# A change to a kernel

A Trainium2 kernel in raw Bass. Each change is traced through the code before it is run; then its result is given, and at the end why.

## The inputs

The reference program's inputs, by name, type and shape:

~~~text
x: float32 [32, 128, 512]
ctx_512: float32 [32, 128, 128]
g_xattn: float32 [1]
g_ffn: float32 [1]
L0_ffn_Wr: float32 [512, 7]
L0_ffn_br: float32 [7]
L0_ffn_gate_bias: float32 [7]
L0_ffn_Wup: float32 [7, 512, 512]
L0_ffn_bup: float32 [7, 512]
L0_ffn_Wgate: float32 [7, 512, 512]
L0_ffn_bgate: float32 [7, 512]
L0_ffn_Wdown: float32 [7, 512, 512]
L0_ffn_bdown: float32 [7, 512]
L0_ffn_Wsu: float32 [512, 512]
L0_ffn_bsu: float32 [512]
L0_ffn_Wsg: float32 [512, 512]
L0_ffn_bsg: float32 [512]
L0_ffn_Wsd: float32 [512, 512]
L0_ffn_bsd: float32 [512]
~~~

## The kernel

This version passes the check below. Parts that the changes do not touch are left out, as marked.

~~~python
import concourse.bass as bass
from concourse import mybir
from contextlib import ExitStack
import numpy as np
F32 = mybir.dt.float32
F16 = mybir.dt.float16
I32 = mybir.dt.int32
ALU = mybir.AluOpType
ACT = mybir.ActivationFunctionType
AX = mybir.AxisListType
P = 128
NB = 32
HID = 512
KT = HID // P
CTX = 128
NH = 32
NKV = 8
D = HID // NH
UNITS = 4
HPU = NH // UNITS
BLK = NH // 2
E_R = 7
E_ALL = 8
TT = 256
# ... lines 25 to 31 stand in the diff
N_TILES = SLOT_TILES + SH_TILES
SH_B0 = SH_A + SLOT_TILES
R_COLS = SLOT_TILES * TT // P
EARLY = NB * SH_A // SH_TILES
HOT_TILES = SH_A - 4
MID = NB * P // 2
XC = 8
ROOTS = (0, 1)
def need(eng, sem, value):
    if isinstance(value, int) and value <= 0:
        return
    eng.wait_ge(sem, value)
def program(nc, a, out):
    ctx = ExitStack()
    phase = ExitStack()
    with ctx:
# ... lines 48 to 51 left out
        wsc = nc.dram_tensor("wsc", (E_ALL * KT, 3, P, 2 * HID), F16, kind="Internal").ap()
        xnd = nc.dram_tensor("xnd", (NB * P, 2 * HID), F16, kind="Internal").ap()
        ysl = nc.dram_tensor("ysl", (SH_B0 * TT, HID), F32, kind="Internal").ap()
        X = sb("X", [P, NB, HID], F32)
        id16 = sb("id16", [P, P], F16)
        id32 = sb("id32", [P, P], F32)
        tri = sb("tri", [P, P], F16)
        one16 = sb("one16", [P, P], F16)
# ... lines 60 to 63 left out
        ln = sb("ln", [P, 6, NB], F32)
# ... lines 65 to 69 left out
        wrs = sb("wrs", [P, 2, KT, E_R], F16)
# ... lines 71 to 78 left out
        lane = sb("lane", [P, P], F16)
# ... lines 80 to 83 left out
        msum = sb("msum", [P, NB, 8], F16)
# ... lines 85 to 92 left out
        with ExitStack() as second:
            def sm(name, shape, dt):
                return sb(name, shape, dt, second)
            x2n = sm("x2n", [P, 4, HID], F32)
            xhl = sm("xhl", [P, 4, 2, HID], F16)
            xhT = sm("xhT", [P, 2, 2 * KT, P], F16)
# ... lines 99 to 105 left out
        with ExitStack() as third:
            row1h = sb("row1h", [P, 2, NB, P], F16, third)
            col1h = sb("col1h", [P, 2, NB, R_COLS], F16, third)
        yg = sb("yg", [P, 4, 2, HID], F32)
        ys = sb("ys", [P, 2, HID], F32)
        ob = sb("ob", [P, 4, HID], F32)
# ... lines 112 to 124 stand in the diff
        rec = sa("rec", [P, 2, NH // 2], F32)
        att = sa("att", [P, 2, HID], F32)
        wst = sa("wst", [P, 2, 3, HID], F32)
        whl = sa("whl", [P, 2, 3, 2, HID], F16)
        phase.close()
        wb = sb("wb", [P, 2, 3, KT, 2, HID], F16)
        bb = sb("bb", [P, 2, 2, KT], F32)
        bd = sb("bd", [P, 2, HID], F32)
        xs = sb("xs", [P, 2, 2, 2 * HID], F16)
        xT = sb("xT", [P, 2, 2, KT, TT], F16)
        u32 = sb("u32", [P, 2, KT, TT], F32)
        uhl = sb("uhl", [P, 2, KT, TT], F16)
        sl = sb("sl", [P, KT, TT], F32)
        g32 = sb("g32", [P, KT, TT], F32)
        ghl = sb("ghl", [P, 2, KT, TT], F16)
        yb = sb("yb", [P, 2, 2, HID], F32)
# ... lines 141 to 147 stand in the diff
                  "rt_mask rt_cnt rt_sel rt_exp lg_read rnk_read hot_ready idT idx_ready phaseC "
                  "xt_done xTa_ready xTv_ready l1_done l2_done l3_done u_ready uh_ready ul_ready s_ready g_ready gh_ready gl_ready y_ready "
                  "ix_ready sct_ready cx shared_in").split():
            S[n] = sem(n)
        neg_in = [sem(f"neg_in{j}") for j in range(2)]
        x_in = [sem(f"x_in{c}") for c in range(XC)]
        c_in = [sem(f"c_in{c}") for c in range(2)]
        w_in = [sem(f"w_in{j}") for j in range(2)]
# ... lines 156 to 165 left out
        added = [sem(f"added{j}") for j in range(2)]
        o_out = [sem(f"o_out{j}") for j in range(2)]
        block = ctx.enter_context(nc.Block())
        Mb, Tb = PS[0], PS[1]
# ... lines 170 to 179 stand in the diff
            body(0, 1, 1)
            with eng.Fori(0, (NB - 4) // 4) as i:
                for k in range(4):
                    body(2 * i + 1 + k // 2, k % 2, (k + 2) % 4)
            body(NB // 2 - 1, 0, NB % 4 + 2)
            body(NB // 2 - 1, 1, NB % 4 + 3)
        def follow(half, par, quad, n):
            b = par + n
            if isinstance(half, int) and 2 * half + b >= NB:
                return None
            return half + b // 2, b % 2, (quad + n) % 4
        def number(half, par):
            return 2 * half + par
        def loads(half):
            if isinstance(half, int):
                return min(max(1, half - SH_A // 2 + 2), SLOT_TILES // 2 + 2)
            return half - SH_A // 2 + 2
        def tokens(half, shared=None):
            if shared is None:
# ... lines 199 to 201 left out
            late = isinstance(half, int) and half < SH_A // 2 or shared == "early"
# ... lines 203 to 215 left out
        def _(sp):
            def load_w(b, par):
                sp.dma_start(wst[:, par, :, :], a["wall"][b]).then_inc(w_in[par], 16)
            xv = a["x"].rearrange("b p d -> p b d")
            n = NB // XC
            ctxv = a["ctx"].rearrange("b t d -> t b d")
            def load_rows(cs):
                for c in cs:
                    sp.dma_start(X[:, c * n:(c + 1) * n, :], xv[:, c * n:(c + 1) * n, :]).then_inc(x_in[c], 16)
            load_rows([0])
            sp.dma_start(C[:, 0:n, :], ctxv[:, 0:n, :]).then_inc(c_in[0], 16)
            load_w(0, 0)
            load_w(1, 1)
            sp.dma_start(gts[:, 0:1], a["g_xattn"].unsqueeze(0).to_broadcast([P, 1])).then_inc(S["const_in"], 16)
            sp.dma_start(gts[:, 1:2], a["g_ffn"].unsqueeze(0).to_broadcast([P, 1])).then_inc(S["const_in"], 16)
            sp.dma_start(brb[:, :], a["br"].unsqueeze(0).to_broadcast([P, E_R])).then_inc(S["const_in"], 16)
# ... lines 232 to 241 stand in the diff
                sp.dma_start(wsc[bass.ds(b, 1)].rearrange("o l p r -> (o p) l r"),
# ... lines 243 to 261 stand in the diff
            def other(i):
                return {"cond": sp.value_load(chg[0:1, bass.ds(i, 1)], min_val=0, max_val=1)}
            def load_layer(l, e, par, cond):
                sp.dma_start(wb[:, par, l, :, :, :].rearrange("p k h c -> p k (h c)"),
                             wsc.rearrange("(e k) l p r -> e l p k r", k=KT)[bass.ds(e, 1), l].rearrange("o p k r -> (o p) k r"), **cond).then_inc(wl_in[l][par], 16)
            def load_bias(e, par, cond):
                sp.dma_start(bb[:, par, :, :].rearrange("p l k -> p (l k)"),
                             a["bcol"][bass.ds(e, 1)].rearrange("o p r -> (o p) r"), **cond).then_inc(bi_in[par], 16)
                sp.dma_start(bd[:, par, :], a["bdown"][bass.ds(e, 1), :].to_broadcast([P, HID]), **cond).then_inc(bi_in[par], 16)
            def store_y(i, par):
                sp.wait_ge(S["y_ready"], 2 * i + 2)
                sp.dma_start(ysl[bass.ds(i * TT, TT), :].rearrange("(t p) c -> p t c", p=P), yb[:, par, :, :]).then_inc(y_out[par], 16)
            def load_x(i, par, b):
                need(sp, S["xt_done"], 2 * i - 2)
                for t in range(2):
                    sp.dma_start(xs[:, par, t, :], xnd[bass.ds((b + t) * P, P), :]).then_inc(xs_in[par], 16)
# ... lines 278 to 282 left out
            def store_x2(i):
                for r in range(4):
                    sp.wait_ge(S["x2l_ready"], 4 * i + r + 1)
                    sp.dma_start(xnd[bass.ds((4 * i + r) * P, P), :], xhl[:, r, :, :].rearrange("p h c -> p (h c)")).then_inc(x2_out[r], 16)
# ... lines 287 to 338 left out
            def early_row(n, par):
                need(sp, S["shared_in"], 2 * n + par - 1)
                sp.dma_start(ys[:, par, :], ysl[bass.ds((2 * n + par) * P, P), :]).then_inc(ys_in[par], 16)
# ... lines 342 to 353 left out
            def put(n, par):
                sp.wait_ge(added[par], 2 * n + 2)
                sp.dma_start(out[bass.ds(4 * n + 2 * par, 2)].rearrange("b p c -> p b c"), ob[:, 2 * par:2 * par + 2, :]).then_inc(o_out[par], 16)
# ... lines 357 to 371 left out
        def _(g):
# ... lines 373 to 378 left out
            link(g.memset(id32[:, :], 0.0))
            link(g.memset(one16[:, :], 1.0))
            g.affine_select(out=id32[:, :], in_=id32[:, :], compare_op=ALU.not_equal, fill=1.0, base=0,
                            pattern=[[-1, P]], channel_multiplier=1).then_inc(S["id_ready"], 1)
            g.wait_ge(S["id_ready"], 2)
            g.tensor_copy(id16[:, :], id32[:, :]).then_inc(S["id_ready"], 1)
# ... lines 385 to 445 stand in the diff
                for k in range(4):
                    g.wait_ge(S["x2n_ready"], 4 * i + k + 1)
                    g.wait_ge(S["x2h_ready"], 4 * i + k + 1)
                    g.tensor_tensor(xhl[:, k, 1, :], x2n[:, k, :], xhl[:, k, 0, :], ALU.subtract).then_inc(S["x2l_ready"], 1)
# ... lines 450 to 455 left out
            def gather(i, par):
                g.wait_ge(S["xt_done"], 2 * i - 2)
                g.nop(nofuse=True)
                g.tensor_copy(ixr[:, par, :], idx[:, bass.ds(2 * (i - SH_A), 2)]).then_inc(S["ix_ready"], 1)
                g.wait_ge(S["ix_ready"], i - SH_A + 1)
                g.nop(nofuse=True)
                for t in range(2):
                    g.indirect_dma_start(out=xs[:, par, t, :], out_offset=None, in_=xnd,
                                         in_offset=bass.IndirectOffsetOnAxis(ap=ixr[:, par, t:t + 1], axis=0)).then_inc(xg_in[par], 16)
# ... lines 465 to 469 left out
            def fetch(n):
                for par in range(2):
                    if not isinstance(n, int):
                        g.wait_ge(added[par], 2 * n)
                        g.nop(nofuse=True)
                    g.tensor_copy(ixf[:, 2 * par:2 * par + 2, :], pos[:, bass.ds(4 * n + 2 * par, 2), :]).then_inc(S["ix_ready"], 1)
                    g.wait_ge(S["ix_ready"], SLOT_TILES + 2 * n + par + 1)
                    g.nop(nofuse=True)
                    for k in range(2):
                        for t in range(2):
                            slot = 2 * par + t
                            g.indirect_dma_start(out=yg[:, slot, k, :], out_offset=None, in_=ysl,
                                                 in_offset=bass.IndirectOffsetOnAxis(ap=ixf[:, slot, k:k + 1], axis=0)).then_inc(yg_in[par], 16)
# ... lines 483 to 486 left out
        def _(act):
            act.wait_ge(S["const_in"], 64)
            act.activation(tg[:, :], gts[:, :], ACT.Tanh).then_inc(S["tanh_done"], 1)
            act.wait_ge(S["id_ready"], 1)
            def root1(n, bs):
# ... lines 492 to 508 stand in the diff
                for odd in range(2):
                    act.wait_ge(S["t_done"], 2 * n + odd + 1)
                    act.activation(Pt[:, u, odd * 4:odd * 4 + 4, :].rearrange("p h s -> p (h s)"), Tb[:, odd, :], ACT.Exp,
                                   scale=float(D) ** -0.5).then_inc(S["exp_done"], 1)
            def evac_o(half, par, hf):
                b = 2 * half + par
                act.wait_ge(S["pv_done"], 2 * b + hf + 1)
                need(act, S["otr_done"], 2 * b + hf - 1)
                act.activation(oT[:, hf, :], AT, ACT.Copy).then_inc(S["oT_ready"], 1)
            def weights_hi(half, par):
                b = 2 * half + par
                act.wait_ge(S["w64_ready"], b + 1)
# ... lines 521 to 551 stand in the diff
                act.wait_ge(S["var2"], n)
                act.activation(ln2[:, 2, bs], mv2[:, bs, 1], ACT.Sqrt, bias=eps[:, 0:1]).then_inc(S["std2"], 1)
            root2(1, slice(0, NB - 1))
            act.wait_ge(S["ln2_ready"], 1)
            def norm2(i, first):
                for k in range(4):
# ... lines 558 to 561 left out
                    act.activation(xhl[:, k, 0, :], X[:, bass.ds(b, 1), :].rearrange("p o c -> p (o c)"),
                                   ACT.Identity, bias=ln2[:, 1, bass.ds(b, 1)], scale=ln2[:, 0, bass.ds(b, 1)]).then_inc(S["x2h_ready"], 1)
            norm2(0, True)
            root2(2, slice(NB - 1, NB))
# ... lines 566 to 568 left out
            def evac_x(i, par):
                act.wait_ge(S["xt_done"], 2 * i + 1)
                need(act, S["l1_done"], 2 * i - 2)
                act.activation(xT[:, par, :, :, 0:P], PS[3][:, 0, :].bitcast(F16).rearrange("p (h k c) -> p h k c", h=2, k=KT),
                               ACT.Copy).then_inc(S["xTa_ready"], 1)
            def up_out(i, par, n_loads):
                for hf in range(2):
                    act.wait_ge(S["l1_done"], 2 * i + hf + 1)
                    if hf == 0:
                        act.wait_ge(bi_in[par], 32 * n_loads)
                        need(act, S["g_ready"], 2 * i - 2)
                    for m in range(2 * hf, 2 * hf + 2):
                        ins = act.activation(u32[:, par, m, :], PS[0][:, hf, bass.ds((m % 2) * TT, TT)], ACT.Identity,
                                             bias=bb[:, par, 0, m:m + 1], scale=1.0 / WS)
                    ins.then_inc(S["u_ready"], 1)
            def gate_out(i, par):
                for hf in range(2):
                    act.wait_ge(S["l2_done"], 2 * i + hf + 1)
                    need(act, S["g_ready"], 2 * i - 1 + hf)
                    for m in range(2 * hf, 2 * hf + 2):
                        ins = act.activation(sl[:, m, :], PS[1][:, hf, bass.ds((m % 2) * TT, TT)], ACT.Silu,
                                             bias=bb[:, par, 1, m:m + 1], scale=1.0 / WS)
# ... lines 591 to 608 left out
        def _(v):
            cv = [0]
            def link(ins):
                cv[0] += 1
                ins.then_inc(S["chain"], 1)
                v.wait_ge(S["chain"], cv[0])
            n = NB // XC
            def stats1(c):
                v.wait_ge(x_in[c], 16)
                for b in range(c * n, (c + 1) * n):
                    ins = v.bn_stats(st1[:, b, :], X[:, b, :])
# ... lines 620 to 623 left out
            def rstd(mv, t, bs):
                link(v.reciprocal(t[:, 3, bs], t[:, 2, bs]))
                link(v.tensor_scalar(t[:, 4, bs], mv[:, bs, 1], EPS, None, ALU.add))
                link(v.tensor_tensor(t[:, 4, bs], t[:, 4, bs], t[:, 3, bs], ALU.mult))
                link(v.tensor_tensor(t[:, 4, bs], t[:, 4, bs], t[:, 3, bs], ALU.mult))
                link(v.tensor_scalar(t[:, 4, bs], t[:, 4, bs], -0.5, 1.5, ALU.mult, ALU.add))
                link(v.tensor_tensor(t[:, 0, bs], t[:, 4, bs], t[:, 3, bs], ALU.mult))
                return v.scalar_tensor_tensor(out=t[:, 1, bs], in0=mv[:, bs, 0], scalar=-1.0, in1=t[:, 0, bs], op0=ALU.mult, op1=ALU.mult)
# ... lines 632 to 634 left out
            rstd(mv1, ln, slice(0, n)).then_inc(S["ln1_ready"], 1)
            v.wait_ge(S["ln1_ready"], 1)
            v.wait_ge(S["tanh_done"], 1)
            def late_stats1(part):
                for c in ((1, 2, 3), (4, 5, 6, 7))[part]:
                    ins = stats1(c)
                    if c < XC - 1:
                        link(ins)
                if part == 1:
                    ins.then_inc(S["var1"], 1)
                    v.wait_ge(S["var1"], 2)
                    v.wait_ge(S["std1"], 2)
                    rstd(mv1, ln, slice(n, NB)).then_inc(S["ln1_ready"], 1)
# ... lines 648 to 673 stand in the diff
                v.wait_ge(S["negx_done"], 2 * b + pair + 1)
                need(v, neg_in[pair], 16 * b)
                v.tensor_copy(negT[:, pair, :], NT).then_inc(S["negT_ready"], 1)
            def normalise(half, par, hf):
                b = 2 * half + par
                v.wait_ge(S["otr_done"], 2 * b + hf + 1)
                v.reciprocal(rec[:, hf, :], Obv[:, :, D]).then_inc(S["rec_done"], 1)
                v.wait_ge(S["rec_done"], 2 * b + hf + 1)
                need(v, S["x1_ready"], b - 1)
                v.scalar_tensor_tensor(out=att[:, par, hf * 256:(hf + 1) * 256].rearrange("p (h d) -> p h d", d=D), in0=Obv[:, :, 0:D],
                                       scalar=tg[:, 0:1], in1=rec[:, hf, :].unsqueeze(2).to_broadcast([P, NH // 2, D]),
                                       op0=ALU.mult, op1=ALU.mult).then_inc(S["att_ready"], 1)
            def stats2(half, par):
                b = 2 * half + par
# ... lines 688 to 736 stand in the diff
                for b in range(bs.start, bs.stop):
                    ins = v.bn_aggr(mv2[:, b, :], st2[:, b, :])
                ins.then_inc(S["var2"], 1)
                v.wait_ge(S["std2"], n)
                v.wait_ge(S["var2"], n)
# ... lines 742 to 747 stand in the diff
                v.tensor_scalar(x2n[:, k, :], X[:, bass.ds(b, 1), :].rearrange("p o c -> p (o c)"), ln2[:, 0, bass.ds(b, 1)],
                                ln2[:, 1, bass.ds(b, 1)], ALU.mult, ALU.add).then_inc(S["x2n_ready"], 1)
            def evac_x2(b, k):
                v.wait_ge(S["t2_done"], b + 1)
                need(v, S["gate_done"], b - 1)
                v.tensor_copy(xhT[:, k % 2, :, :], Rb16[k % 2]).then_inc(S["x2T_ready"], 1)
# ... lines 754 to 756 left out
            stats2(NB // 2 - 1, 1)
            stats_to(2, slice(NB - 1, NB))
            v.wait_ge(S["whi_ready"], NB)
            v.wait_ge(S["wlo_ready"], NB - 1)
            v.tensor_tensor(whl[:, 1, :, 1, :], wst[:, 1, :, :], whl[:, 1, :, 0, :], ALU.subtract).then_inc(S["wlo_ready"], 1)
# ... lines 762 to 770 left out
            def over_b(ap):
                return ap.unsqueeze(1).to_broadcast([P, NB, ap.shape[-1]])
            def over_e(ap):
                return ap.unsqueeze(2).to_broadcast([P, NB, 8])
            def logits():
# ... lines 776 to 778 left out
                v.scalar_tensor_tensor(out=gate[:, :, 0:E_R], in0=LG[:, :, 0:E_R], scalar=1.0 / WS, in1=over_b(brb[:, :]),
                                            op0=ALU.mult, op1=ALU.add).then_inc(S["lg_read"], 1)
                v.wait_ge(S["lg_read"], 1)
                link(v.tensor_tensor(bia[:, :, 0:E_R], gate[:, :, 0:E_R], over_b(gbb[:, :]), ALU.add))
            def choose():
# ... lines 784 to 794 left out
                v.tensor_tensor(msum[:, :, :], oh[:, 0, :, :], oh[:, 1, :, :], ALU.add).then_inc(S["rt_mask"], 1)
                link(v.tensor_tensor(mx[:, :], sel[:, 0, :], sel[:, 1, :], ALU.max))
                v.tensor_tensor(sel[:, :, :], sel[:, :, :], mx[:, :].unsqueeze(1).to_broadcast([P, 2, NB]), ALU.subtract).then_inc(S["rt_sel"], 1)
            def place():
# ... lines 799 to 814 left out
                ends, nxt, s = 1, 2, 1
                while s < 8:
                    link(v.tensor_copy(e8[:, nxt, 0:s], e8[:, ends, 0:s]))
                    link(v.tensor_tensor(e8[:, nxt, s:8], e8[:, ends, s:8], e8[:, ends, 0:8 - s], ALU.add))
                    ends, nxt, s = nxt, nxt + 1, 2 * s
# ... lines 820 to 857 left out
            def evac_x(i, par):
                v.wait_ge(S["xt_done"], 2 * i + 2)
                need(v, S["l1_done"], 2 * i - 2)
                v.tensor_copy(xT[:, par, :, :, P:TT], PS[3][:, 1, :].bitcast(F16).rearrange("p (h k c) -> p h k c", h=2, k=KT)).then_inc(S["xTv_ready"], 1)
            def split_u(i, par):
                for hf in range(2):
# ... lines 864 to 868 left out
                    v.tensor_tensor(uhl[:, 1, ms, :], u32[:, par, ms, :], uhl[:, 0, ms, :], ALU.subtract).then_inc(S["ul_ready"], 1)
            def gating(i, par):
                for hf in range(2):
                    ms = slice(2 * hf, 2 * hf + 2)
                    v.wait_ge(S["s_ready"], 2 * i + hf + 1)
                    v.tensor_tensor(g32[:, ms, :], sl[:, ms, :], u32[:, par, ms, :], ALU.mult).then_inc(S["g_ready"], 1)
# ... lines 875 to 878 left out
                    v.tensor_tensor(ghl[:, 1, ms, :], g32[:, ms, :], ghl[:, 0, ms, :], ALU.subtract).then_inc(S["gl_ready"], 1)
            def down_out(i, par, stored):
                for t in range(2):
# ... lines 882 to 884 left out
                    v.scalar_tensor_tensor(out=yb[:, par, t, :], in0=PS[2][:, t, :], scalar=1.0 / WS, in1=bd[:, par, :],
                                           op0=ALU.mult, op1=ALU.add).then_inc(S["y_ready"], 1)
            def add_shared(b, y):
                xv = X[:, bass.ds(b, 1), :].rearrange("p o c -> p (o c)")
                v.scalar_tensor_tensor(out=xv, in0=y, scalar=tg[:, 1:2], in1=xv, op0=ALU.mult, op1=ALU.add).then_inc(S["shared_in"], 1)
            def add_routed(n, par):
                for k in range(2):
                    for t in range(2):
# ... lines 893 to 905 left out
                        v.scalar_tensor_tensor(out=res, in0=yg[:, slot, k, :], scalar=prb[:, k, bass.ds(b, 1)], in1=xv,
                                               op0=ALU.mult, op1=ALU.add).then_inc(done, 1)
# ... lines 908 to 911 left out
            def tile(half, par, stored, early=None, late=None, hots=None):
# ... lines 913 to 926 left out
                if early is not None:
# ... lines 928 to 932 left out
                if late is not None:
# ... lines 934 to 947 left out
            v.tensor_scalar(idx[:, :], PS[2][:, 0, 0:R_COLS], float(MID), None, ALU.add).then_inc(S["idx_ready"], 1)
# ... lines 949 to 961 left out
            for par in range(2):
                tile(N_TILES // 2 - 1, par, SH_B0 // 2, late=N_TILES - 2 + par - SH_B0)
            add_routed(NB // 4 - 1, 1)
# ... lines 965 to 1076 stand in the diff
            tr_o(NB // 2 - 1, 1, 1)
            def tr_x2(b, k):
                pe.wait_ge(S["x2l_ready"], b + 1)
                need(pe, S["x2T_ready"], b - 1)
                for n in range(2 * KT):
                    ins = pe.transpose(Rb16[k % 2][:, n, :], xhl[:, k, n // KT, (n % KT) * P:(n % KT + 1) * P], id16[:, :])
                ins.then_inc(S["t2_done"], 1)
            def gates(b, k):
                pe.wait_ge(S["x2T_ready"], b + 1)
                terms = [(xh, wh, kt) for xh, wh in ((0, 0), (0, 1), (1, 0)) for kt in range(KT)]
                for n, (xh, wh, kt) in enumerate(terms):
                    ins = pe.matmul(PS[0][:, 0, bass.ds(b * 8, E_R)], xhT[:, k % 2, xh * KT + kt, :], wrs[:, wh, kt, :],
                                    start=(n == 0), stop=(n == len(terms) - 1))
                ins.then_inc(S["gate_done"], 1)
            pe.wait_ge(S["qT1_ready"], NB)
            pe.wait_ge(S["qT0_ready"], NB)
            pe.wait_ge(S["wrs_ready"], 2)
            pe.wait_ge(S["max_done"], 2 * UNITS * NB)
# ... lines 1095 to 1104 left out
            pe.wait_ge(S["exp_done"], 2 * UNITS * NB)
            pe.wait_ge(S["att_ready"], 2 * NB)
# ... lines 1107 to 1201 left out
~~~

## The check

Each version is built for the chip and then run in the instruction-level simulator with its race detector on. The run must end, and the outputs must be finite and agree with the reference within bounds. A version can fail by a data race, a semaphore race, a deadlock, NaN or inf, wrong values, a read of memory that it has not written, or a refusal by the build. The simulator fills memory that was never written with NaN and refuses most reads of bytes that still belong to an earlier tile.

## Change 1, to the kernel above

~~~diff
--- before.py
+++ after.py
@@ -25,7 +25,9 @@
 EPS = 1e-5
 WS = 64.0
 BIG = 3.0e38
-VW = 2 * D
+STRIP = 2 * D
+VW = STRIP
+HPG = NH // NKV
 SLOT_TILES = NB * P * 2 // TT + E_R - 1
 SH_TILES = NB * P // TT
 SH_A = SH_TILES // 2
@@ -112,13 +114,11 @@
         def sa(name, shape, dt):
             return sb(name, shape, dt, phase)
         C = sa("C", [P, NB, NKV * D], F32)
-        xn32 = sa("xn32", [P, 2, HID], F32)
-        qcat = sa("qcat", [P, 2, NH, 4, D], F16)
-        kcat = sa("kcat", [P, 4, NKV, 2, 4, D], F16)
-        qT = sa("qT", [P, 2, BLK, P], F16)
-        kT = sa("kT", [P, 2, NKV, P], F16)
-        negm = sa("negm", [P, 2, 2, BLK // 2], F16)
-        negT = sa("negT", [BLK, 2, P], F16)
+        qx = sa("qx", [P, 2, HPG, NKV, STRIP], F32)
+        qT = sa("qT", [P, 4, 2, HPG, P], F32)
+        kT = sa("kT", [P, 4, 2, P], F32)
+        negm = sa("negm", [P, 2, BLK], F32)
+        negT = sa("negT", [BLK, 2, P], F32)
         Pt = sa("Pt", [P, UNITS, HPU, P], F32)
         Va = sa("Va", [P, 4, NKV, VW], F32)
         oT = sa("oT", [P, 2, HID], F32)
@@ -141,7 +141,7 @@
         PS = [ctx.enter_context(nc.psum_tensor(f"PS{i}", [P, 2, 512], F32)) for i in range(4)]
         S = {}
         for n in ("const_in wr_in id_ready vone tanh_done var1 std1 ln1_ready chain chainp "
-                  "xn_ready kh_ready qh_ready k_split q_split tk_done tq0_done tq1_done kT_ready qT0_ready qT1_ready "
+                  "xq_ready tk_done tq0_done tq1_done kT_ready qT0_ready qT1_ready "
                   "va_ready oT_ready otr_done m_done max_done negx_done negT_ready t_done exp_done pv_done att_ready x1_ready rec_done st2_ready "
                   "w64_ready whi_ready wlo_ready "
                   "var2 std2 ln2_ready x2n_ready x2h_ready x2l_ready t2_done x2T_ready gate_done wrs_ready wrh_ready "
@@ -170,10 +170,11 @@
         Rb = PS[2]
         Ob = PS[3]
         Rb16 = [Rb[:, j, :].bitcast(F16).rearrange("p (n c) -> p n c", c=P) for j in range(2)]
+        Rb32 = [Rb[:, j, :].rearrange("p (n c) -> p n c", c=P) for j in range(2)]
         AT = Ob[:, 0, :]
         Obv = Ob[:, 1, :].rearrange("p (h c) -> p h c", c=VW)
         Obt = Ob[:, 1, :].rearrange("p (c h d) -> p c h d", c=4, h=4)
-        NT = Ob[0:BLK, 1, 0:P // 2].bitcast(F16)
+        NT = Ob[0:BLK, 1, 0:P]
         LG = PS[0][:, 0, 0:NB * 8].rearrange("p (b e) -> p b e", e=8)
         def over_batches(eng, body):
             body(0, 0, 0)
@@ -232,10 +233,9 @@
             sp.dma_start(gbb[:, :], a["gbias"].unsqueeze(0).to_broadcast([P, E_R])).then_inc(S["const_in"], 16)
             sp.dma_start(wr32[:, :, :], a["wr"].rearrange("(k p) e -> p k e", p=P)).then_inc(S["wr_in"], 16)
             load_rows([1, 2, 3])
-            def neg_rows(half, par, pair):
+            def neg_rows(half, par, quad, pair):
                 sp.wait_ge(S["negT_ready"], 2 * number(half, par) + pair + 1)
-                sp.dma_start(qT[3 * D::64, par, BLK // 2 * pair:BLK // 2 * (pair + 1), :],
-                             negT[:, pair, :]).then_inc(neg_in[pair], 16)
+                sp.dma_start(qT[D::STRIP, quad, pair, :, :], negT[:, pair, :]).then_inc(neg_in[pair], 16)
             def store_w(half, par, last):
                 b = number(half, par)
                 sp.wait_ge(S["wlo_ready"], b + 1)
@@ -243,19 +243,22 @@
                              whl[:, par, :, :, :].rearrange("p l h c -> p l (h c)")).then_inc(w_out[par], 16)
                 if not last:
                     load_w(b + 2, par)
-            neg_rows(0, 0, 0)
+            neg_rows(0, 0, 0, 0)
             load_rows([4, 5])
             sp.dma_start(C[:, n:NB, :], ctxv[:, n:NB, :]).then_inc(c_in[1], 16)
+            neg_rows(0, 0, 0, 1)
             def body(half, par, quad):
                 nx = follow(half, par, quad, 1)
-                neg_rows(half, par, 1)
-                if isinstance(half, int) and number(half, par) == 0:
+                start = isinstance(half, int) and number(half, par) == 0
+                if start:
                     load_rows([6, 7])
-                if not (isinstance(half, int) and number(half, par) == 0):
+                if nx is not None:
+                    neg_rows(*nx, 0)
+                if not start:
                     pv = (half - 1, 1) if par == 0 else (half, 0)
                     store_w(*pv, nx is None)
                 if nx is not None:
-                    neg_rows(*nx[:2], 0)
+                    neg_rows(*nx, 1)
             over_batches(sp, body)
             def expert(i):
                 return sp.value_load(etab[0:1, bass.ds(i, 1)], min_val=0, max_val=E_ALL - 1)
@@ -385,61 +388,48 @@
             g.affine_select(out=tri[:, :], in_=one16[:, :], compare_op=ALU.is_gt, fill=0.0, base=0,
                             pattern=[[1, P]], channel_multiplier=-1).then_inc(S["id_ready"], 1)
             for par in range(2):
-                g.memset(qcat[:, par, :, 3, :], 0.0).then_inc(S["vone"], 1)
-            for quad in range(4):
-                g.memset(kcat[:, quad, :, :, 3, :], 0.0).then_inc(S["vone"], 1)
+                g.memset(qx[:, par, :, :, D:STRIP], 0.0).then_inc(S["vone"], 1)
             g.memset(Va[:, :, :, :], 0.0).then_inc(S["vone"], 1)
-            g.wait_ge(S["vone"], 7)
+            g.wait_ge(S["vone"], 3)
             g.memset(Va[:, :, :, D:D + 1], 1.0).then_inc(S["vone"], 1)
-            for quad in range(4):
-                g.memset(kcat[:, quad, :, :, 3, 0:1], 1.0).then_inc(S["vone"], 1)
             g.iota(tok[:, :], pattern=[[P, NB]], base=-MID, channel_multiplier=1, allow_small_or_imprecise_dtypes=True).then_inc(S["id_ready"], 1)
             g.iota(lane[:, :], pattern=[[1, P]], base=0, channel_multiplier=0, allow_small_or_imprecise_dtypes=True).then_inc(S["id_ready"], 1)
             g.iota(rev8[:, :], pattern=[[-1, 8]], base=8, channel_multiplier=0, allow_small_or_imprecise_dtypes=True).then_inc(S["id_ready"], 1)
             g.iota(it[:, :], pattern=[[1, SLOT_TILES]], base=0, channel_multiplier=0, allow_small_or_imprecise_dtypes=True).then_inc(S["id_ready"], 1)
             g.memset(etab[:, 0:SH_A], E_R).then_inc(S["idx_ready"], 1)
             g.memset(etab[:, SH_B0:N_TILES], E_R).then_inc(S["idx_ready"], 1)
-            def split_kq(half, par, quad):
+            def values(half, par, quad):
                 b = 2 * half + par
                 need(g, S["pv_done"], 2 * (b - 3))
-                g.nop(nofuse=True)
-                ck = C[:, bass.ds(b, 1), :].rearrange("p o (h d) -> p (o h) d", d=D)
-                for dup in range(2):
-                    ins = g.tensor_copy(kcat[:, quad, :, dup, 0:3:2, :], ck.unsqueeze(2).to_broadcast([P, NKV, 2, D]))
-                ins.then_inc(S["kh_ready"], 1)
-                g.wait_ge(S["kh_ready"], b + 1)
-                g.nop(nofuse=True)
-                cv = C[:, bass.ds(b, 1), :].rearrange("p o (h d) -> p (o h) d", d=D)
-                g.tensor_tensor(kcat[:, quad, :, :, 1, :], cv.unsqueeze(2).to_broadcast([P, NKV, 2, D]),
-                                kcat[:, quad, :, :, 0, :], ALU.subtract).then_inc(S["k_split"], 1)
                 g.tensor_copy(Va[:, quad, :, 0:D], C[:, bass.ds(b, 1), :].rearrange("p o (h d) -> p (o h) d", d=D)).then_inc(S["va_ready"], 1)
-                g.wait_ge(S["qh_ready"], b + 1)
-                g.wait_ge(S["xn_ready"], b + 1)
-                g.tensor_tensor(qcat[:, par, :, 0, :], xn32[:, par, :].rearrange("p (h d) -> p h d", d=D),
-                                qcat[:, par, :, 1, :], ALU.subtract).then_inc(S["q_split"], 1)
             def residual(half, par):
                 b = 2 * half + par
                 g.wait_ge(S["att_ready"], 2 * b + 2)
                 xv = X[:, bass.ds(b, 1), :].rearrange("p o c -> p (o c)")
                 g.tensor_tensor(xv, xv, att[:, par, :], ALU.add).then_inc(S["x1_ready"], 1)
+            def weights64(half, par):
+                g.wait_ge(w_in[par], 16 * (half + 1))
+                g.tensor_scalar(wst[:, par, :, :], wst[:, par, :, :], WS, None, ALU.mult).then_inc(S["w64_ready"], 1)
             def weights_lo(half, par):
                 b = 2 * half + par
                 g.wait_ge(S["whi_ready"], b + 1)
                 g.tensor_tensor(whl[:, par, :, 1, :], wst[:, par, :, :], whl[:, par, :, 0, :], ALU.subtract).then_inc(S["wlo_ready"], 1)
             g.wait_ge(c_in[0], 16)
-            g.wait_ge(S["ln1_ready"], 1)
-            split_kq(0, 0, 0)
-            split_kq(0, 1, 1)
+            values(0, 0, 0)
+            values(0, 1, 1)
             def body(half, par, quad):
-                if not (isinstance(half, int) and number(half, par) == 0):
-                    residual(*((half - 1, 1) if par == 0 else (half, 0)))
+                start = isinstance(half, int) and number(half, par) == 0
+                pv = (half - 1, 1) if par == 0 else (half, 0)
                 after = follow(half, par, quad, 2)
-                if isinstance(half, int) and number(half, par) == 0:
+                if after is not None:
+                    values(*after)
+                if not start:
+                    weights_lo(*pv)
+                weights64(half, par)
+                if not start:
+                    residual(*pv)
+                if isinstance(half, int) and number(half, par) == 1:
                     g.wait_ge(c_in[1], 16)
-                if after is not None:
-                    split_kq(*after)
-                if not (isinstance(half, int) and number(half, par) == NB - 1):
-                    weights_lo(half, par)
             over_batches(g, body)
             residual(NB // 2 - 1, 1)
             def low2(i):
@@ -492,17 +482,17 @@
                 act.wait_ge(S["var1"], n)
                 act.activation(ln[:, 2, bs], mv1[:, bs, 1], ACT.Sqrt, bias=eps[:, 0:1]).then_inc(S["std1"], 1)
             root1(1, slice(0, NB // XC))
-            act.wait_ge(c_in[0], 16)
             act.wait_ge(S["ln1_ready"], 1)
-            def high(half, par, quad):
+            def queries(half, par):
                 b = 2 * half + par
                 need(act, S["tq1_done"], b - 1)
-                act.activation(qcat[:, par, :, 1:3, :], X[:, bass.ds(b, 1), :].rearrange("p o (h d) -> p (o h) d", d=D).unsqueeze(2).to_broadcast([P, NH, 2, D]),
-                               ACT.Identity, bias=ln[:, 1, bass.ds(b, 1)], scale=ln[:, 0, bass.ds(b, 1)]).then_inc(S["qh_ready"], 1)
-            def evac_q0(half, par):
+                act.activation(qx[:, par, :, :, 0:D].rearrange("p m k d -> p k m d"),
+                               X[:, bass.ds(b, 1), :].rearrange("p o (k m d) -> p (o k) m d", m=HPG, d=D),
+                               ACT.Identity, bias=ln[:, 1, bass.ds(b, 1)], scale=ln[:, 0, bass.ds(b, 1)]).then_inc(S["xq_ready"], 1)
+            def evac_q0(half, par, quad):
                 b = 2 * half + par
                 act.wait_ge(S["tq0_done"], b + 1)
-                act.activation(qT[:, par, 0:8, :], Rb16[1], ACT.Copy).then_inc(S["qT0_ready"], 1)
+                act.activation(qT[:, quad, 0, :, :], Rb32[1], ACT.Copy).then_inc(S["qT0_ready"], 1)
             def exps(half, par, u):
                 n = UNITS * (2 * half + par) + u
                 need(act, S["pv_done"], 2 * (2 * half + par) + u // 2 - 1)
@@ -521,31 +511,30 @@
                 if not (isinstance(b, int) and b < 2):
                     act.wait_ge(w_out[par], 16 * half)
                 act.activation(whl[:, par, :, 0, :], wst[:, par, :, :], ACT.Copy).then_inc(S["whi_ready"], 1)
-            high(0, 0, 0)
-            evac_q0(0, 0)
-            high(0, 1, 1)
+            queries(0, 0)
+            queries(0, 1)
+            evac_q0(0, 0, 0)
+            evac_q0(0, 1, 1)
             act.wait_ge(S["wrs_ready"], 1)
             act.activation(wrs[:, 0, :, :], wr32[:, :, :], ACT.Copy).then_inc(S["wrh_ready"], 1)
             def body(half, par, quad):
-                nx = follow(half, par, quad, 1)
                 after = follow(half, par, quad, 2)
-                if nx is not None:
-                    evac_q0(*nx[:2])
                 start = isinstance(half, int) and number(half, par) == 0
+                if after is not None:
+                    queries(*after[:2])
                 exps(half, par, 0)
                 exps(half, par, 1)
                 if not start:
                     evac_o(*((half - 1, 1) if par == 0 else (half, 0)), 1)
-                if isinstance(half, int) and (half, par) == ROOTS:
-                    root1(2, slice(NB // XC, NB))
-                    act.wait_ge(S["ln1_ready"], 2)
-                    act.wait_ge(c_in[1], 16)
                 if after is not None:
-                    high(*after)
+                    evac_q0(*after)
                 exps(half, par, 2)
                 weights_hi(half, par)
                 exps(half, par, 3)
                 evac_o(half, par, 0)
+                if isinstance(half, int) and (half, par) == ROOTS:
+                    root1(2, slice(NB // XC, NB))
+                    act.wait_ge(S["ln1_ready"], 2)
             over_batches(act, body)
             evac_o(NB // 2 - 1, 1, 1)
             def root2(n, bs):
@@ -648,26 +637,22 @@
                     v.wait_ge(S["ln1_ready"], 2)
                     v.wait_ge(S["wrh_ready"], 1)
                     v.tensor_tensor(wrs[:, 1, :, :], wr32[:, :, :], wrs[:, 0, :, :], ALU.subtract).then_inc(S["wrs_ready"], 1)
-            def norm1(half, par):
-                b = 2 * half + par
-                need(v, S["q_split"], b - 1)
-                v.tensor_scalar(xn32[:, par, :], X[:, bass.ds(b, 1), :].rearrange("p o c -> p (o c)"), ln[:, 0, bass.ds(b, 1)],
-                                ln[:, 1, bass.ds(b, 1)], ALU.mult, ALU.add).then_inc(S["xn_ready"], 1)
-            def evac_k(half, par):
+            def evac_k(half, par, quad):
                 b = 2 * half + par
                 v.wait_ge(S["tk_done"], b + 1)
-                v.tensor_copy(kT[:, par, :, :], Rb16[0]).then_inc(S["kT_ready"], 1)
-            def evac_q1(half, par):
+                v.tensor_copy(kT[:, quad, :, :], Rb32[0][:, 0:2, :]).then_inc(S["kT_ready"], 1)
+            def evac_q1(half, par, quad):
                 b = 2 * half + par
                 v.wait_ge(S["tq1_done"], b + 1)
-                v.tensor_copy(qT[:, par, 8:16, :], Rb16[0]).then_inc(S["qT1_ready"], 1)
+                v.tensor_copy(qT[:, quad, 1, :, :], Rb32[0]).then_inc(S["qT1_ready"], 1)
             def maxes(half, par, u):
                 b = number(half, par)
                 if u % 2 == 0:
                     need(v, S["negx_done"], 2 * b - 1 + u // 2)
                 for odd in range(2):
                     v.wait_ge(S["m_done"], 2 * (UNITS * b + u) + odd + 1)
-                    v.tensor_reduce(negm[:, u // 2, odd, u % 2 * 4:u % 2 * 4 + 4], Mb[:, odd, :].rearrange("p (j t) -> p j t", t=CTX),
+                    s = u % 2 * 2 + odd
+                    v.tensor_reduce(negm[:, u // 2, s * HPG:(s + 1) * HPG], Mb[:, odd, :].rearrange("p (j t) -> p j t", t=CTX),
                                     AX.X, ALU.max, negate=True).then_inc(S["max_done"], 1)
             def evac_neg(half, par, pair):
                 b = number(half, par)
@@ -688,49 +673,47 @@
                 v.wait_ge(S["x1_ready"], b + 1)
                 v.bn_stats(st2[:, bass.ds(b, 1), :].rearrange("p o c -> p (o c)"),
                            X[:, bass.ds(b, 1), :].rearrange("p o c -> p (o c)")).then_inc(S["st2_ready"], 1)
-            def weights64(half, par):
-                b = 2 * half + par
-                v.wait_ge(w_in[par], 16 * (half + 1))
-                v.tensor_scalar(wst[:, par, :, :], wst[:, par, :, :], WS, None, ALU.mult).then_inc(S["w64_ready"], 1)
-            norm1(0, 0)
-            norm1(0, 1)
             v.wait_ge(S["wr_in"], 16)
             v.tensor_scalar(wr32[:, :, :], wr32[:, :, :], WS, None, ALU.mult).then_inc(S["wrs_ready"], 1)
-            evac_k(0, 0)
-            evac_q1(0, 0)
+            evac_k(0, 0, 0)
+            evac_q1(0, 0, 0)
             maxes(0, 0, 0)
             maxes(0, 0, 1)
             evac_neg(0, 0, 0)
+            evac_k(0, 1, 1)
             maxes(0, 0, 2)
+            maxes(0, 0, 3)
+            evac_neg(0, 0, 1)
+            maxes(0, 1, 0)
+            evac_q1(0, 1, 1)
             def body(half, par, quad):
                 nx = follow(half, par, quad, 1)
                 after = follow(half, par, quad, 2)
                 pv = (half - 1, 1) if par == 0 else (half, 0)
                 start = isinstance(half, int) and number(half, par) == 0
                 if nx is not None:
-                    evac_k(*nx[:2])
-                maxes(half, par, 3)
+                    maxes(*nx[:2], 1)
                 if not start:
                     normalise(*pv, 0)
+                if after is not None:
+                    evac_k(*after)
                 if isinstance(half, int) and number(half, par) < 2:
                     late_stats1(number(half, par))
-                if after is not None:
-                    norm1(*after[:2])
-                evac_neg(half, par, 1)
-                weights64(half, par)
                 if nx is not None:
-                    maxes(*nx[:2], 0)
-                    evac_q1(*nx[:2])
+                    maxes(*nx[:2], 2)
+                    evac_neg(*nx[:2], 0)
+                if not (isinstance(half, int) and number(half, par) < 2):
+                    stats2(half - 1, par)
                 if nx is not None:
-                    maxes(*nx[:2], 1)
+                    maxes(*nx[:2], 3)
                 if not start:
                     normalise(*pv, 1)
+                if after is not None:
+                    maxes(*after[:2], 0)
                 if nx is not None:
-                    evac_neg(*nx[:2], 0)
-                if not start:
-                    stats2(*pv)
-                if nx is not None:
-                    maxes(*nx[:2], 2)
+                    evac_neg(*nx[:2], 1)
+                if after is not None:
+                    evac_q1(*after)
             over_batches(v, body)
             def stats_to(n, bs):
                 v.wait_ge(S["st2_ready"], bs.stop)
@@ -742,6 +725,7 @@
                 rstd(mv2, ln2, bs).then_inc(S["ln2_ready"], 1)
                 v.wait_ge(S["ln2_ready"], n)
             normalise(NB // 2 - 1, 1, 0)
+            stats2(NB // 2 - 1, 0)
             stats_to(1, slice(0, NB - 1))
             def norm2(b, k):
                 need(v, S["x2l_ready"], b - 3)
@@ -965,112 +949,118 @@
         @block.tensor
         def _(pe):
             pe.wait_ge(S["id_ready"], 4)
-            pe.wait_ge(S["vone"], 12)
+            pe.wait_ge(S["vone"], 4)
             def tr_k(half, par, quad):
                 b = 2 * half + par
-                pe.wait_ge(S["k_split"], b + 1)
+                pe.wait_ge(S["va_ready"], b + 1)
                 need(pe, S["qT1_ready"], b)
-                for kv in range(NKV):
-                    ins = pe.transpose(Rb16[0][:, kv, :], kcat[:, quad, kv, :, :, :].rearrange("p o r d -> p (o r d)"), id16[:, :])
+                for g in range(2):
+                    ins = pe.transpose(Rb32[0][:, g, :], Va[:, quad, 4 * g:4 * g + 4, :].rearrange("p k d -> p (k d)"), id32[:, :])
                 ins.then_inc(S["tk_done"], 1)
-            def tr_q(half, par, part):
-                b = 2 * half + par
-                if part == 0:
-                    pe.wait_ge(S["q_split"], b + 1)
+            def tr_q(half, par, g):
+                b = 2 * half + par
+                if g == 0:
+                    pe.wait_ge(S["xq_ready"], b + 1)
                     need(pe, S["qT0_ready"], b)
                 else:
                     pe.wait_ge(S["kT_ready"], b + 1)
-                for j in range(BLK // 2):
-                    blk = part * BLK // 2 + j
-                    ins = pe.transpose(Rb16[1 - part][:, j, :], qcat[:, par, 2 * blk:2 * blk + 2, :, :].rearrange("p h r d -> p (h r d)"), id16[:, :])
-                ins.then_inc(S["tq1_done"] if part else S["tq0_done"], 1)
-            def scores_max(half, par, u, odd):
-                b = 2 * half + par
-                if u == 0:
-                    pe.wait_ge(S["kT_ready"], b + 1)
-                    pe.wait_ge(S["qT0_ready"], b + 1)
-                if u == 2:
-                    pe.wait_ge(S["qT1_ready"], b + 1)
-                need(pe, S["max_done"], 2 * (UNITS * b + u) + odd - 1)
-                rows = slice(64 * odd, 64 * odd + 3 * D)
-                for j in range(HPU // 2):
-                    ins = pe.matmul(Mb[:, odd, j * P:(j + 1) * P], qT[rows, par, 4 * u + j, :], kT[rows, par, 2 * u + j // 2, :],
-                                    start=True, stop=True)
-                ins.then_inc(S["m_done"], 1)
-            def scores_T(half, par, u, odd):
+                for m in range(HPG):
+                    ins = pe.transpose(Rb32[1 - g][:, m, :], qx[:, par, m, 4 * g:4 * g + 4, :].rearrange("p k d -> p (k d)"), id32[:, :])
+                ins.then_inc(S["tq1_done"] if g else S["tq0_done"], 1)
+            def strip(u, odd, rows):
+                s = u % 2 * 2 + odd
+                return slice(STRIP * s, STRIP * s + rows)
+            def scores_max(half, par, quad, u):
+                b = number(half, par)
+                pe.wait_ge(S["kT_ready"], b + 1)
+                pe.wait_ge(S["qT1_ready"] if u // 2 else S["qT0_ready"], b + 1)
+                for odd in range(2):
+                    need(pe, S["max_done"], 2 * (UNITS * b + u) + odd - 1)
+                for m in range(HPG):
+                    for odd in range(2):
+                        rows = strip(u, odd, D)
+                        ins = pe.matmul(Mb[:, odd, m * P:(m + 1) * P], qT[rows, quad, u // 2, m, :], kT[rows, quad, u // 2, :],
+                                        start=True, stop=True)
+                        if m == HPG - 1:
+                            ins.then_inc(S["m_done"], 1)
+            def scores_T(half, par, quad, u):
                 b = number(half, par)
                 pe.wait_ge(neg_in[u // 2], 16 * (b + 1))
-                need(pe, S["exp_done"], 2 * (UNITS * b + u) + odd - 1)
-                rows = slice(64 * odd, 64 * odd + 3 * D + 1)
-                for kv in range(2):
-                    ins = pe.matmul(Tb[:, odd, kv * 256:(kv + 1) * 256], kT[rows, par, 2 * u + kv, :],
-                                    qT[rows, par, 4 * u + 2 * kv:4 * u + 2 * kv + 2, :].rearrange("p n c -> p (n c)"),
-                                    start=True, stop=True)
-                ins.then_inc(S["t_done"], 1)
-            def step(half, par, u, nxt):
                 for odd in range(2):
-                    if nxt is not None:
-                        scores_max(*nxt, odd)
-                    scores_T(half, par, u, odd)
+                    need(pe, S["exp_done"], 2 * (UNITS * b + u) + odd - 1)
+                    rows = strip(u, odd, D + 1)
+                    pe.matmul(Tb[:, odd, :], kT[rows, quad, u // 2, :], qT[rows, quad, u // 2, :, :].rearrange("p m c -> p (m c)"),
+                              start=True, stop=True).then_inc(S["t_done"], 1)
             def outputs(half, par, quad, hf):
                 b = 2 * half + par
                 pe.wait_ge(S["exp_done"], 2 * (UNITS * b + 2 * hf + 2))
-                pe.wait_ge(S["va_ready"], b + 1)
                 need(pe, S["oT_ready"], 2 * b + hf)
                 for c in range(4):
-                    u, kv = 2 * hf + c // 2, c % 2
-                    heads = Pt[:, u, :, :].rearrange("p (o m) s -> p o (m s)", o=2)[:, :, kv * 2 * P:(kv + 1) * 2 * P]
-                    ins = pe.matmul(AT[VW * c:VW * (c + 1), :], Va[:, quad, 2 * u + kv, :], heads, start=True, stop=True)
+                    u, odd = 2 * hf + c // 2, c % 2
+                    heads = Pt[:, u, odd * HPG:(odd + 1) * HPG, :].rearrange("p m s -> p (m s)")
+                    ins = pe.matmul(AT[VW * c:VW * (c + 1), :], Va[:, quad, 4 * hf + c, :], heads, start=True, stop=True)
                 ins.then_inc(S["pv_done"], 1)
             def tr_o(half, par, hf):
                 b = 2 * half + par
                 pe.wait_ge(S["oT_ready"], 2 * b + hf + 1)
-                if isinstance(b, int) and b == NB - 1:
-                    pe.wait_ge(S["negT_ready"], 2 * NB)
-                else:
-                    pe.wait_ge(S["negT_ready"], 2 * b + 3 + hf)
+                before = 2 * b + 4 + hf
+                pe.wait_ge(S["negT_ready"], min(before, 2 * NB) if isinstance(b, int) else before)
                 need(pe, S["att_ready"], 2 * b + hf)
-                for odd in range(2):
-                    for n in range(2):
-                        j = odd * 2 + n
-                        ins = pe.transpose(Obt[:, :, 2 * n + odd, :], oT[:, hf, j * P:(j + 1) * P], id32[:, :])
+                for m in range(HPG):
+                    ins = pe.transpose(Obt[:, :, m, :], oT[:, hf, m * P:(m + 1) * P], id32[:, :])
                 ins.then_inc(S["otr_done"], 1)
             def tr_neg(half, par, pair):
                 b = number(half, par)
                 pe.wait_ge(S["max_done"], 2 * (UNITS * b + 2 * pair + 2))
-                need(pe, S["att_ready"], 2 * b - 2 + pair)
-                pe.transpose(NT, negm[:, pair, :, :].rearrange("p o j -> p (o j)"), id16[:, :]).then_inc(S["negx_done"], 1)
+                need(pe, S["negT_ready"], 2 * b + pair)
+                need(pe, S["att_ready"], 2 * b - 3 + pair)
+                pe.transpose(NT, negm[:, pair, :], id32[:, :]).then_inc(S["negx_done"], 1)
             tr_k(0, 0, 0)
             tr_q(0, 0, 0)
             tr_q(0, 0, 1)
-            for u in range(3):
-                for odd in range(2):
-                    scores_max(0, 0, u, odd)
-                if u == 1:
-                    tr_neg(0, 0, 0)
+            scores_max(0, 0, 0, 0)
+            scores_max(0, 0, 0, 1)
+            tr_neg(0, 0, 0)
+            tr_k(0, 1, 1)
+            tr_q(0, 1, 0)
+            scores_max(0, 0, 0, 2)
+            scores_max(0, 0, 0, 3)
+            tr_neg(0, 0, 1)
+            scores_max(0, 1, 1, 0)
+            tr_q(0, 1, 1)
             def body(half, par, quad):
                 nx = follow(half, par, quad, 1)
-                if nx is not None:
-                    tr_k(*nx)
-                    tr_q(*nx[:2], 0)
+                after = follow(half, par, quad, 2)
                 start = isinstance(half, int) and number(half, par) == 0
                 pv = (*((half - 1, 1) if par == 0 else (half, 0)), (quad - 1) % 4)
-                step(half, par, 0, (half, par, 3))
+                scores_T(half, par, quad, 0)
+                if nx is not None:
+                    scores_max(*nx, 1)
                 if not start:
                     tr_o(*pv[:2], 0)
-                tr_neg(half, par, 1)
-                step(half, par, 1, nx and (*nx[:2], 0))
+                if after is not None:
+                    tr_k(*after)
                 if not start:
                     outputs(*pv, 1)
+                scores_T(half, par, quad, 1)
                 if nx is not None:
-                    tr_q(*nx[:2], 1)
-                step(half, par, 2, nx and (*nx[:2], 1))
+                    scores_max(*nx, 2)
+                    tr_neg(*nx[:2], 0)
+                if after is not None:
+                    tr_q(*after[:2], 0)
+                scores_T(half, par, quad, 2)
+                if nx is not None:
+                    scores_max(*nx, 3)
                 if not start:
                     tr_o(*pv[:2], 1)
+                outputs(half, par, quad, 0)
+                scores_T(half, par, quad, 3)
+                if after is not None:
+                    scores_max(*after, 0)
                 if nx is not None:
-                    tr_neg(*nx[:2], 0)
-                step(half, par, 3, nx and (*nx[:2], 2))
-                outputs(half, par, quad, 0)
+                    tr_neg(*nx[:2], 1)
+                if after is not None:
+                    tr_q(*after[:2], 1)
             over_batches(pe, body)
             tr_o(NB // 2 - 1, 1, 0)
             outputs(NB // 2 - 1, 1, NB % 4 + 3, 1)
~~~

### Trace

**Step 1. The diff in order.**
- Constants: `STRIP = 32`, `VW = 32` (unchanged value), `HPG = 4`.
- Buffers: `xn32`, `qcat`, `kcat` go. `qx` arrives, `qT` and `kT` become F32 with four slots, and `negm` and `negT` become F32.
- Semaphores: `xn_ready kh_ready qh_ready k_split q_split` are replaced by `xq_ready`.
- PSUM views: `Rb32` is added and `NT` is now fp32 in `Ob` bank 1.
- SP: `neg_rows` gains `quad`, writes partitions 16, 48, 80, 112, and its calls move one batch ahead.
- Pool: memsets shrink, `values` replaces `split_kq`, and `weights64` arrives from Vector.
- Act: `queries` replaces `high`, `evac_q0` runs two batches ahead, and `root1(2, ...)` moves to the end of its body.
- Vector: `norm1` goes, and `maxes`, `evac_k`, `evac_q1` and `evac_neg` are reordered and run further ahead.
- PE: fp32 transposes, 32-row strips, and a new body order.

**Step 2. Space.** Removed or old sizes per partition: 4096 + 8192 + 8192 + 8192 + 4096 + 64 + 512 = 33344 bytes. New: `qx` 8192, `qT` 16384, `kT` 4096, `negm` 128, `negT` 1024 = 29824. The phase shrinks by 3520 bytes.

**Step 3. First writers.** `qx` columns 16..31 are zeroed by two memsets and `Va` by one. After `g.wait_ge(S["vone"], 3)` the ones go in, making 4, which is what `pe.wait_ge(S["vone"], 4)` asks. `queries` fills `qx[..., 0:D]` before `xq_ready`. The transposes therefore read only written bytes. `id32` is covered by `id_ready`, 4.

**Step 4. Do heads and rows line up?** X is viewed as `(k m d)`, so head = 4·kv + m. `tr_q` group g puts kv = 4g + s at rows 32s, and `kT` row 32s + 16 holds the 1 from `Va`. `strip(u, odd, ...)` gives s = 2·(u%2) + odd. `negm` column is 4s + m, and the DMA to `[4, 4, 128]` takes rows in that order. `outputs` uses c = s with `Va[:, quad, 4 * hf + c, :]`, and `Obt[:, :, m, :]` gives local head 4c + m. These agree. `NT` is `[16, 128]` fp32 for a `[128, 16]` input, also right.

**Step 5. Row tiles sharing a bank.** The Trainium skill's PSUM page warns that two TensorE writes from different row tiles must not meet in one bank. In `scores_max` u = 0 uses strips 0 and 1 in banks 0 and 1, and u = 1 uses strips 2 and 3 in the same banks. The `max_done` waits, 2(4b+u)+odd−1, require the previous reading of each bank, hence its matmuls. `scores_T` has the same guard through `exp_done`. Nothing collides.

**Step 6. Slot reuse.** `evac_q0` for b = 4 writes `qT` slot 0 after `tq0_done` 5. That transpose follows `scores_T(0, ...)` on PE, whose matmuls complete in program order. Negative-row DMAs: `evac_neg` waits `neg_in[pair]` at 16·b, so one DMA per semaphore is in flight.

**Step 7. Data for normalisation.** `ln1_ready` 1 covers batches 0..3. `queries(2)` and `queries(3)` run in bodies 0 and 1, and `queries(4)` runs in body 2, after `act.wait_ge(S["ln1_ready"], 2)`. The values are there, if body 1 can reach that line.

**Step 8. Counts through the prologue and body 0.** Vector's prologue does maxes (0,0)..(0,3) and (1,0), so `max_done` = 10 and `negT_ready` = 2. Body 0: PE `scores_max(1,1)` needs 9 and 10. Vector adds maxes (1,1) = 12, and `late_stats1(0)` waits, beside Vector's own `chain`, only for `x_in` 1..3, which are issued on SP before anything blocks it. Then (1,2) = 14, `evac_neg(1,0)`, (1,3) = 16, (2,0) = 18, `evac_neg(1,1)` makes `negT_ready` 4, and `evac_q1(2)`. PE's `scores_max(2,0)` needs 15 and 16, `qT0_ready` 3 and `kT_ready` 3, all supplied. Body 0 completes.

**Step 9. Body 1: can Vector finish `late_stats1(1)` where it now stands?** Vector's order is `maxes(2,1)` (`max_done` = 20), `normalise(0,0)`, `evac_k(3)`, then `late_stats1(1)`. Chunks 4..7 arrive, `var1` becomes 2, and then comes `v.wait_ge(S["std1"], 2)`. The second `std1` comes only from Act's `root1(2, slice(NB // XC, NB))`.

In Act's body 1 that line now stands after `exps(half, par, 3)` and `evac_o(half, par, 0)`. `exps(1,3)` has n = 7 and waits `t_done` 15. So Vector waits for PE's `scores_T(1, ..., 3)`.

**Step 10. Can PE reach `scores_T(1,3)` without Vector?** PE body 1:
- `scores_T(1,0)`; `scores_max(2,1)` needs 17 and 18.
- `tr_o(0,0)` needs `negT_ready` 4, met. `tr_k(3)` needs `va_ready` 4 and `qT1_ready` 3, met. `outputs(0,1)`, `scores_T(1,1)`.
- `scores_max(2,2)` needs 19 and 20, met exactly.
- `tr_neg(2,0)` needs `max_done` 20, `negT_ready` 4, `att_ready` 1, all met.
- `tr_q(3,0)`, `scores_T(1,2)` pass.
- `scores_max(2,3)`: `2 * (UNITS * b + u) + odd - 1` with b = 2, u = 3 is 21, then 22. `max_done` is 20.

The 21st increment comes from `maxes(2,2)`, which Vector issues after `late_stats1(1)`. `scores_T(1,3)` is behind `scores_max(2,3)` in PE's program, and behind `tr_o(0,1)`, which wants `negT_ready` 5 from `evac_neg(2,0)`, also after `late_stats1(1)`.

The ring is closed: Vector waits `std1` 2; Act waits `t_done` 15 before producing it; PE waits `max_done` 21 before `t_done` 15; only Vector gives 21.

**Step 11. Is there an escape?** Could `ROOTS` mean another batch? It is `(0, 1)`, and `over_batches` calls the second body with half 0, par 1, which is b = 1. `std1` has no other printed incrementer. In the old order `root1(2, ...)` stood after `exps(1,1)` and `evac_o(0,1)`, so it did not depend on `exps(1,3)`. The waits are unconditional, so timing cannot avoid the ring.

**Step 12. Remaining places.** On Pool body 1, `weights_lo(0)` waits `whi_ready` 1 and then `weights64(1)` gives `w64_ready` 2 for Act's `weights_hi(1)`; that chain holds. `c_in[1]` is waited for before `values(4)`. `stats2` begins at b = 2 for batch 0.

**Step 13. Weighing.** Layout, space, bank use and reuse close. The cycle in batch 1 among Vector, Act and PE exists on every schedule and precedes any output, with no race found ahead of it. The forecast is that the run stops with these three engines waiting for ever.

Verdict before the run: it deadlocks (chance of passing: 3 in 100).

### Result

The version deadlocked.

~~~text
DeadlockException: Deadlock detected!
simulate(): machine quiescent with 15 timeline(s) still parked — deadlock:
  Core 0: ACT waits for PE, PE waits for DVE, DVE waits for ACT.
  The program has branches, so an instruction said to be still to come may never run.
  Core 0: ACT is stuck at I-1861 (Activation, kernel.py:501): t_done (Sem124) is 14 and must be >= 15. PE I-5393 (Matmult, kernel.py:992) would add 1, b
~~~

## Trying a fix

Steps 9 and 10 found this fault: Act's `t_done` 14 against 15 is `exps(1,3)`, and the message's ring ACT, PE, DVE is theirs; its text is cut after Act. The repair must give `std1` 2 before Act needs unit 2 or 3 of batch 1.

~~~diff
--- before.py
+++ after.py
@@ -527,4 +527,7 @@
                 if not start:
                     evac_o(*((half - 1, 1) if par == 0 else (half, 0)), 1)
+                if isinstance(half, int) and (half, par) == ROOTS:
+                    root1(2, slice(NB // XC, NB))
+                    act.wait_ge(S["ln1_ready"], 2)
                 if after is not None:
                     evac_q0(*after)
@@ -533,7 +536,4 @@
                 exps(half, par, 3)
                 evac_o(half, par, 0)
-                if isinstance(half, int) and (half, par) == ROOTS:
-                    root1(2, slice(NB // XC, NB))
-                    act.wait_ge(S["ln1_ready"], 2)
             over_batches(act, body)
             evac_o(NB // 2 - 1, 1, 1)
~~~

Before `root1(2, ...)` Act now needs `t_done` 12 and `pv_done` 2. PE reaches both with `max_done` at most 20, which `maxes(2,1)` gives ahead of `late_stats1(1)`. Vector's `normalise(0,0)` and `evac_k(3)` need nothing of Act beyond that point. Act's wait for `ln1_ready` 2 needs only the `rstd` that follows `std1`, and `queries(4)` still comes later. No count changes. The remaining risk is a hidden race or wrong value in later batches; the waits recounted there close. Chance of passing: 88 in 100.

The patched version passed the check.

The run confirms that no ring is left and that outputs, races and memory reads pass; the patched version was not run on a chip. The patch cures the fault. In batch 1 Act now waits for `var1` 2 and `ln1_ready` 2 before `evac_q0(3)`. No full recount of the later batches is printed, so for them "the waits recounted there close" rests on the run. The fix's "before Act needs unit 2 or 3" is too strict: `t_done` 14 already covers unit 2, so only unit 3 must come later. No other printed place shows this slip.

## Why change 1 failed

Each engine runs its waits in program order, as the code shows, so a producer must not stand behind a wait that only work after its consumer's own wait can feed. In the passing kernel `root1(2, ...)` stood after `evac_o` and ahead of units 2 and 3. A chip would hang too, as the Trainium skill's page "Debugging Trainium Hangs" says of unsatisfiable waits (not run).

The trace in hindsight. Steps 9 and 10 decided it and recount correctly. One remark in step 1 is too broad and plays no part in the ring: only the pair 1 calls of `neg_rows` move one batch ahead, since the old body already called pair 0 for the next batch. Step 9's "`var1` becomes 2" rests partly on left-out lines, since the first increment is not printed; the message's "DVE waits for ACT" bears it out, because Vector must pass `v.wait_ge(S["var1"], 2)` before it waits for `std1`. The patched version's pass in the simulator agrees with what steps 3, 4 and 6 say of first writes, layout and slot reuse. The check does not name row tiles meeting in one bank, so step 5 rests on the waits it counts.

To carry over. When a producer call is moved later in one engine's order, or its consumer's wait is moved earlier in another's, list every wait now in front of the producer and check that none needs, directly or through other engines, work that the consumer's engine issues after its own wait.
